# A change to a kernel

A Trainium2 kernel in Tile. Each change is traced through the code before it is run; then its result is given, and at the end why.

## The inputs

From the reference program:

~~~python
kernel_name = 'mk_adj_preln_d2_adj_1024_c7a37e'
def setup_inputs(seed: int = 0):
    np.random.seed(seed)
    _w = jnp.asarray
    def _rec_inputs():
        import jax
        import jax.numpy as jnp
        _gk = jax.random.key(seed)
        x = 7.22e-05 + 1 * jax.random.normal(jax.random.fold_in(_gk, 1), (2708, 1024), jnp.float32)
        _w = (1.0 + jnp.arange(2708, dtype=jnp.float32)) ** -0.5
        _w = _w / _w.mean()
        _pij = jnp.clip(0.0118168 * _w[:, None] * _w[None, :], 0.0, 1.0)
        _a = jax.random.uniform(jax.random.fold_in(_gk, 2), (2708, 2708)) < _pij
        adj = _a.astype(jnp.int32)
        return x, adj
    x, adj = _rec_inputs()
    def _L0_gnn_setup():
        import jax, jax.numpy as jnp
        import numpy as np
        N, D, O = (8192, 1024, 1024)
        key = jax.random.key(seed)
        ks = jax.random.split(key, 6)
        s = 1.0 / np.sqrt(D)
        x = jax.random.normal(ks[0], (N, D), dtype=jnp.float32)
        adj = jax.random.randint(ks[1], (N, N), 0, 2, dtype=jnp.int32)
        Wf = jax.random.normal(ks[2], (D, D), dtype=jnp.float32) * s
        Wg = jax.random.normal(ks[3], (D, D), dtype=jnp.float32) * s
        W = jax.random.normal(ks[4], (D, O), dtype=jnp.float32) * s
        bf = jnp.zeros((D,), dtype=jnp.float32)
        bg = jnp.zeros((D,), dtype=jnp.float32)
        bW = jnp.zeros((O,), dtype=jnp.float32)
        return {'x': x, 'adj': adj, 'Wf': Wf, 'bf': bf, 'Wg': Wg, 'bg': bg, 'W': W, 'bW': bW}
    _L0_gnn_all = _L0_gnn_setup()
    _L0_gnn_in = {k: v for k, v in _L0_gnn_all.items() if k in ('Wf', 'bf', 'Wg', 'bg', 'W', 'bW', )}
    del _L0_gnn_all
    def _L1_gnn_setup():
        import jax, jax.numpy as jnp
        import numpy as np
        N = 8192
        F_IN = 1024
        F_OUT = 1024
        ALPHA = 0.2
        NEG_INF = -9000000000000000.0
        key = jax.random.key(seed)
        k0, k1, k2, k3, k4 = jax.random.split(key, 5)
        input = jax.random.normal(k0, (N, F_IN), dtype=jnp.float32)
        W = jax.random.normal(k1, (F_IN, F_OUT), dtype=jnp.float32) * np.sqrt(2.0 / (F_IN + F_OUT)).astype(np.float32)
        a1 = jax.random.normal(k2, (F_OUT, 1), dtype=jnp.float32) * 0.05
        a2 = jax.random.normal(k3, (F_OUT, 1), dtype=jnp.float32) * 0.05
        adj = jax.random.randint(k4, (N, N), 0, 2, dtype=jnp.int32)
        return {'input': input, 'adj': adj, 'W': W, 'a1': a1, 'a2': a2}
    _L1_gnn_all = _L1_gnn_setup()
    _L1_gnn_in = {k: v for k, v in _L1_gnn_all.items() if k in ('W', 'a1', 'a2', )}
    del _L1_gnn_all
    return {
        "x": x,
        "adj": adj,
        "L0_gnn_Wf": _L0_gnn_in["Wf"],
        "L0_gnn_bf": _L0_gnn_in["bf"],
        "L0_gnn_Wg": _L0_gnn_in["Wg"],
        "L0_gnn_bg": _L0_gnn_in["bg"],
        "L0_gnn_W": _L0_gnn_in["W"],
        "L0_gnn_bW": _L0_gnn_in["bW"],
        "L1_gnn_W": _L1_gnn_in["W"],
        "L1_gnn_a1": _L1_gnn_in["a1"],
        "L1_gnn_a2": _L1_gnn_in["a2"],
    }
~~~

## The kernel

This version passes the check below. Parts that the changes do not touch are left out, as marked.

~~~python
from contextlib import ExitStack
import concourse.bass as bass
import concourse.tile as tile
from concourse import mybir
from concourse.masks import make_identity
from concourse._compat import with_exitstack
FP = mybir.dt.float32
BF = mybir.dt.bfloat16
I32 = mybir.dt.int32
AF = mybir.ActivationFunctionType
OP = mybir.AluOpType
AX = mybir.AxisListType
BIG = 2.0 ** 100
EPS = 1e-5
ALPHA = 0.2
P = 128
W = 512
B32 = 32
M1, M5, M6, M7, M3, M2, M4 = range(7)
BY_SCORES = (M1, M6, M5, M2, M7, M3, M4)
class InOrder:
    class Engine:
        def __init__(self, owner, engine):
            self.owner, self.engine = owner, engine
        def __getattr__(self, name):
            f = getattr(self.engine, name)
            def issue(*a, **k):
                i = f(*a, **k)
                return self.owner.tc.keep_in_program_order(i) if self.owner.hold else i
            return issue
    def __init__(self, tc):
        self.tc, self.nc, self.hold = tc, tc.nc, False
        self.vector = self.Engine(self, tc.nc.vector)
    def __getattr__(self, name):
        return getattr(self.nc, name)
# ... lines 36 to 51 left out
):
    nc = InOrder(tc)
    N, D = x.shape
    NC = D // P
    NH = NC // 2
    NP = N // W
    NM = P // 2
    NY = N - NP * W - P
    assert NP == 5 and 0 < NY <= B32 and NY % 2 == 0
    width = [W + NM, W + NM, W + NY, W, W]
    base = [sum(width[:p]) for p in range(NP)]
    F = W // P
    MONO, TINY = F * NP, F * NP + 1
    NT = TINY + 1
# ... lines 66 to 68 left out
    places = [[(slice(0, P), start_of_tile(t))] for t in range(MONO)]
    places.append([(slice(0, NM), base[0] + W), (slice(NM, P), base[1] + W)])
    places.append([(slice(B32 * g, B32 * g + NY), base[2] + W) for g in range(P // B32)])
    pieces = [[(t, P) for t in full(p)] + ([(MONO, NM), (MONO, NM), (TINY, NY)][p:p + 1] if p < 3 else [])
              for p in range(NP)]
    first_col = [sum(len(q) for q in pieces[:p]) for p in range(NP)]
    NCOL = sum(len(q) for q in pieces)
    HALF = first_col[1] + F
    col_of = {t: first_col[p] + i for p in reversed(range(NP)) for i, (t, _) in enumerate(pieces[p])}
    pairs = [(t, t + 1) for t in range(0, MONO, 2)]
    NQ = len(pairs)
    pair_of = {t: (t // 2, t % 2) for t in range(MONO)}
    LEFT = NQ
    units = pairs + [(MONO, TINY)]
    order_of_units = [(q, k) for k in range(2) for q in range(NQ)] + [(LEFT, 0), (LEFT, 1)]
    WX, HX = width[0], width[0] // 2
    consts = ctx.enter_context(tc.tile_pool(name="consts", bufs=1))
    slots = ctx.enter_context(tc.tile_pool(name="slots", bufs=54))
    strm = ctx.enter_context(tc.tile_pool(name="strm", bufs=12))
    gts = ctx.enter_context(tc.tile_pool(name="gts", bufs=1))
    stats = ctx.enter_context(tc.tile_pool(name="stats", bufs=4))
    psum = ctx.enter_context(tc.tile_pool(name="psum", bufs=8, space=bass.MemoryType.PSUM))
    dram = ctx.enter_context(tc.tile_pool(name="dram", bufs=1, space=bass.MemoryType.DRAM))
    def slot(name, shape=(P, WX), dt=FP):
        return slots.tile(list(shape), dt, tag="slot", name=name)
    def stream(name, shape=(P, D), dt=FP):
        return strm.tile(list(shape), dt, tag="strm", name=name)
    def in_16(o, i):
        n = o.shape[0]
        k = n // 16 * 16
        return [(o, i)] if n in (k, 1) or not k or i.shape[0] != n else [(o[:k], i[:k]), (o[k:], i[k:])]
    def load(o, i):
        for a, b in in_16(o, i):
            tc.keep_in_program_order(nc.sync.dma_start(a, b))
    def store(o, i):
        for a, b in in_16(o, i):
            nc.gpsimd.dma_start(a, b)
    def bank(name, shape=(P, W), dt=FP):
        return psum.tile(list(shape), dt, tag="bank", name=name)
    def both(name):
        return [gts.tile([P, NH * WX], FP, tag=f"gt{e}", name=f"{name}{e}") for e in range(2)]
    hs_d = [dram.tile([P, 8, NH, P], FP, name=f"hs_d{q}") for q in range(NQ)]
    groups = [[q, q + 1] for q in range(0, NQ, 2)]
    group_of = {q: (i, j) for i, g in enumerate(groups) for j, q in enumerate(g)}
    assert sorted(group_of) == list(range(NQ))
    hg_d = [[dram.tile([P, 7, len(g), W], FP, name=f"hg{l}_d{i}") for i, g in enumerate(groups)] for l in range(2)]
    hsl_d = dram.tile([P, 2, NH, P], FP, name="hsl_d")
    hgl_d = [dram.tile([P, 2, W + P], FP, name=f"hgl{l}_d") for l in range(2)]
    md_d = dram.tile([P, 7, NH, W], FP, name="md_d")
    wt_d = [dram.tile([P, 4, NH, W], FP, name=f"wt{l}_d") for l in range(2)]
    mk_d = [dram.tile([P, NQ + 1, 2, width[p]], BF, name=f"mk_d{p}") for p in range(NP)]
    x1_d = [dram.tile([P if t < TINY else NY, D], FP, name=f"x1_d{t}") for t in range(NT)]
    ident = consts.tile([P, P], FP, name="ident")
    make_identity(nc, ident)
    identb = consts.tile([P, P], BF, name="identb")
    nc.vector.tensor_copy(identb, ident)
    eps = consts.tile([P, 1], FP, name="eps")
    nc.vector.memset(eps, EPS)
    ones = consts.tile([P, P], FP, name="ones")
    nc.vector.memset(ones, 1.0)
    tinyT = consts.tile([P, 2, NH, B32], FP, name="tinyT")
    picks = []
    for name, gs in (("pick_lo", (0, 1)), ("pick_hi", (0, 2, 3))):
        t = consts.tile([P, P], FP, name=name)
        cols = lambda g: ident[:, B32 * g:B32 * (g + 1)]
        nc.gpsimd.tensor_tensor(t[:, :B32], cols(gs[0]), cols(gs[1]), OP.add)
        for g in gs[2:]:
            nc.gpsimd.tensor_tensor(t[:, :B32], t[:, :B32], cols(g), OP.add)
        for g in range(1, P // B32):
            nc.gpsimd.tensor_copy(t[:, B32 * g:B32 * (g + 1)], t[:, :B32])
        picks.append(t)
    carry = consts.tile([P, 2, NH, P], FP, name="carry")
    flip = [0]
    def copy(o, i):
        flip[0] ^= 1
        (nc.vector.tensor_copy if flip[0] else nc.scalar.copy)(o, i)
    later, credit = [], [0.0]
    def put(us, go, fetch=None, takes_psum=False, ready=None):
        later.append([us, fetch, go, takes_psum, ready])
    def one():
        for it in later[:2]:
            if it[1]:
                it[1]()
                it[1] = None
        us, _, go = later.pop(0)[:3]
        go()
        return us
    def behind(us, psum_free=False):
        credit[0] = min(credit[0] + us, 2 * us)
        while later and credit[0] > 0 and (psum_free or not later[0][3]) and (not later[0][4] or later[0][4]()):
            credit[0] -= one()
    def flush():
        while later:
            one()
    wab = [consts.tile([P, D], FP, name=f"wab{k}") for k in range(2)]
    def row_to_all(v, t):
        load(t, bass.AP(tensor=v.tensor, offset=v.offset, ap=[[0, P], [1, D]]))
        return t
    junk = consts.tile([P, W], BF, name="junk")
    def dot(o, a, b, more=0.0):
        n = o.shape[0]
        part = stats.tile([P, 2], FP, name="part")
        for e in range(2):
            nc.vector.scalar_tensor_tensor(junk[:n], a[e], 1.0, b[e], op0=OP.mult, op1=OP.mult, accum_out=part[:n, e:e + 1])
        nc.vector.scalar_tensor_tensor(o, part[:n, 0:1], more, part[:n, 1:2], op0=OP.add, op1=OP.add)
    def halves(t):
        return [t[:, e * W:(e + 1) * W] for e in range(2)]
    def row_halves(name, from_stream=False):
        return halves(stream(name)) if from_stream else [slot(name)[:, :W] for _ in range(2)]
    def spread(o, cols):
        at = 0
        for g in range(0, len(cols), 4):
            ps = bank("sp_ps")
            w = 0
            for cl in cols[g:g + 4]:
                n = cl.shape[0]
                nc.tensor.transpose(ps[:, w:w + n], cl.to_broadcast([n, P]), ident[:n, :n])
                w += n
            copy(o[:, at:at + w], ps[:, :w])
            at += w
    def add(o, a, b):
        nc.vector.tensor_tensor(o, a, b, OP.add)
    def sub(o, a, b):
        nc.vector.tensor_tensor(o, a, b, OP.subtract)
    def columns_of(p, col):
        return [col[:n, i:i + 1] for i, (_, n) in enumerate(pieces[p])]
    def load_rows_of(t, o, a):
        for e in range(2):
            if t == TINY:
                nc.gpsimd.memset(o[e], 0.0)
            for ps, r in places[t]:
                load(o[e][ps], a[r:r + ps.stop - ps.start, e * W:(e + 1) * W])
    def by_quarters(a, r, e):
        return [(slice(B32 * g, B32 * g + NY), a[r:r + NY, e * W + g * P:e * W + (g + 1) * P]) for g in range(P // B32)]
    of_rows = {}
    def moments(t):
        n = t[0].shape[0]
        st = stats.tile([P, 2, 6], FP, name="bn")
        for e in range(2):
            nc.vector.bn_stats(st[:n, e], t[e])
        mv = stats.tile([P, 2], FP, name="mv")
        nc.vector.bn_aggr(mv[:n], st[:n].rearrange("p a b -> p (a b)"))
        rs = stats.tile([P, 2], FP, name="rs")
        nc.scalar.activation(rs[:n, :1], mv[:n, 1:2], AF.Sqrt, bias=eps[:n])
        of_rows[id(t)] = mv, rs
    def normalize(t, into=None):
        n = t[0].shape[0]
        if id(t) not in of_rows:
            moments(t)
        mv, rs = of_rows.pop(id(t))
        nc.vector.reciprocal(rs[:n, :1], rs[:n, :1])
        nc.vector.tensor_scalar(rs[:n, 1:], mv[:n, :1], rs[:n, :1], -1.0, op0=OP.mult, op1=OP.mult)
        for e in range(2):
            nc.scalar.activation((into or t)[e], t[e], AF.Relu, bias=rs[:n, 1:], scale=rs[:n, :1])
    def left_h(l, hm, ht):
        for e in range(2):
            store(hgl_d[l][:, e, :W], hm[e])
            for d in range(NH):
                g = slice(B32 * d, B32 * (d + 1))
                store(hgl_d[l][g, e, W:], ht[e][g, d * P:(d + 1) * P])
    def pair_h(l, q, ha, hb):
        n = P
        on = nc.vector if l else nc.gpsimd
        g1, g2 = stream("g1", (P, 2, W)), stream("g2", (P, 2, W))
        s1, s2, s3, s4 = g1[:n, 0], g1[:n, 1], g2[:n, 0], g2[:n, 1]
        on.tensor_tensor(s1, ha[1], hb[1], OP.add)
        on.tensor_tensor(s2, s1, ha[0], OP.subtract)
        on.tensor_tensor(s3, ha[0], ha[1], OP.subtract)
        on.tensor_tensor(s4, hb[0], s2, OP.subtract)
        i, j = group_of[q]
        for m, h in ((M1, ha[0]), (M2, hb[0]), (M4, hb[1])):
            store(hg_d[l][i][:n, m, j], h)
        store(hg_d[l][i][:n, M5:M6 + 1, j], g1[:n])
        store(hg_d[l][i][:n, M7:M3 + 1, j], g2[:n])
    u = consts.tile([P, NC], FP, name="u")
    v = consts.tile([P, NC], FP, name="v")
    c0 = consts.tile([P, 1], FP, name="c0")
    r_ = consts.tile([P, NCOL], FP, name="r")
    vb = [None, None]
    made, turned_tiles = set(), set()
    def make_pairs():
        xs, hT = {}, {}
        def fetch(q):
            xs[q] = []
            for t in units[q]:
                xs[q].append(row_halves("x"))
                load_rows_of(t, xs[q][-1], x)
        def norms(q):
            for k in range(2):
                normalize(xs[q][k])
        def rows(q):
            left_h(0, *xs[q]) if q == LEFT else pair_h(0, q, *xs[q])
        def turned(q, k, e):
            t = units[q][k]
            ps = bank("h_ps", (P, NH, P))
            for c in range(NH):
                nc.tensor.transpose(ps[:, c, :], xs[q][k][e][:, c * P:(c + 1) * P], ident)
            for i, (s, n) in enumerate(pieces[0]):
                if s == t:
                    o = first_h[e].rearrange("p (c i) -> p c i", c=NH)[:, :, i * P:i * P + n]
                    nc.vector.tensor_copy(o, ps[:, :, :n])
            return ps
        def transposes(q):
            if q == LEFT:
                two = stream("hsl", (P, 2, NH, P))
                for e in range(2):
                    nc.scalar.copy(two[:, e], turned(q, 0, e))
                    nc.scalar.copy(tinyT[:, e], turned(q, 1, e)[:, :, :B32])
                store(hsl_d.rearrange("p e c j -> p (e c j)"), two.rearrange("p e c j -> p (e c j)"))
            else:
                ts = [stream("hsT", (P, 2, NH, P)) for _ in range(4)]
                hT[q] = ts, lambda i: ts[i // 2][:, i % 2]
                for k, e, i in ((0, 0, 0), (0, 1, 3), (1, 0, 7), (1, 1, 6)):
                    nc.scalar.copy(hT[q][1](i), turned(q, k, e))
            turned_tiles.update(units[q])
        def sums(q):
            if q == LEFT:
                return
            ts, i = hT.pop(q)
            at = {m: i(k) for k, m in enumerate(BY_SCORES)}
            add(at[M5], i(7), at[M4])
            sub(at[M6], at[M5], at[M1])
            sub(at[M7], at[M1], i(7))
            sub(at[M3], at[M2], at[M6])
            for g, t in enumerate(ts):
                store(hs_d[q][:, 2 * g:2 * g + 2].rearrange("p m c j -> p (m c j)"), t.rearrange("p m c j -> p (m c j)"))
        def dots(q):
            for k, t in enumerate(units[q]):
                c = col_of[t]
                dot(r_[:, c:c + 1], xs[q][k], [vb[e][:, :W] for e in range(2)], c0)
                if t == MONO:
                    nc.gpsimd.dma_start(r_[:NM, HALF:HALF + 1], r_[NM:, c:c + 1])
        def drop(q, what):
            seen.setdefault(q, set()).add(what)
            if len(seen[q]) == 2:
                xs.pop(q)
        def last(q):
            sums(q)
            drop(q, "sums")
            made.add(q)
        def bias(q):
            dots(q)
            drop(q, "dots")
        seen = {}
        put_norms = lambda q: put(4.2, lambda: norms(q), lambda: fetch(q))
        put_rows = lambda q: put(0.5, lambda: rows(q))
        put_dots = lambda q: put(3.2, lambda: bias(q), ready=lambda: vb[0] is not None)
        todo = [0, 1, LEFT] + list(range(2, NQ))
        put_norms(todo[0])
        for i, q in enumerate(todo):
            if i + 1 < len(todo):
                put_norms(todo[i + 1])
            put_rows(q)
            put(0.5, lambda q=q: transposes(q), takes_psum=True)
            if i > 1:
                put_dots(q)
            put(2.7 if q != LEFT else 0.0, lambda q=q: last(q))
            if i == 1:
                put_dots(todo[0])
                put_dots(todo[1])
    def make_until(q):
        while min(q, NQ - 1) not in made:
            one()
    def load_rows(w, c, name):
        t = stream(name)
        load(t, w[c * P:(c + 1) * P, :])
        return t
    wgT, wfT, M, m_left = [None, None], {}, {}, {}
    def fetch_wg(b):
        return [load_rows(wg, 4 * b + i, "wg") for i in range(4)]
    def transposed_wg(b, ws):
        wgT[b] = [slot(f"wgT{c}_{b}")[:, :W] for c in range(NC)]
        turn = lambda ps, c, i: nc.tensor.transpose(ps[:, i * P:(i + 1) * P], ws[i][:, c * P:(c + 1) * P], ident)
        if b == 0:
            ps = [bank("wT_ps") for _ in range(NC)]
# ... lines 344 to 354 left out
    def bias_of_g(i, ws):
        dot(u[:, i:i + 1], halves(ws[i % 4]), halves(bfb))
    def transposed_wf(a):
        wt = rows_of_wf.pop(a)
        wfT[a] = [slot(f"wfT{a}_{e}", (P, NH, P)) for e in range(2)]
        for e in range(2):
            ps = bank("wT_ps", (P, NH, P))
            for c in range(NH):
                nc.tensor.transpose(ps[:, c, :], wt[:, e * W + c * P:e * W + (c + 1) * P], ident)
            nc.scalar.copy(wfT[a][e], ps)
        dot(v[:, a:a + 1], halves(wt), halves(bgb))
    def side_of_q(m, k, s):
        m_left[m, k] = s
        store(md_d[:, m, k, :], s)
    def half_row_of_M(a, b):
        ps = bank("M_ps")
        for c in range(NC):
            nc.tensor.matmul(ps, wfT[a][c // NH][:, c % NH, :], wgT[b][c], start=(c == 0), stop=(c == NC - 1))
        M[a, b] = slot(f"M{a}_{b}")[:, :W]
        nc.scalar.copy(M[a, b], ps)
        if b == 0:
            side_of_q(M1 if a < NH else M2, a % NH, M[a, b])
    def left_of_q(k):
        a11, a12, a21, a22 = M.pop((k, 0)), M.pop((k + NH, 0)), M.pop((k, 1)), M.pop((k + NH, 1))
        s1, s2, s4 = (slot(f"ms{i}")[:, :W] for i in range(3))
        add(s1, a21, a22)
        side_of_q(M5, k, s1)
        sub(s2, s1, a11)
        side_of_q(M6, k, s2)
        sub(s4, a12, s2)
        side_of_q(M3, k, s4)
        sub(a21, a11, a21)
        side_of_q(M7, k, a21)
        side_of_q(M4, k, a22)
# ... lines 389 to 394 left out
    later[0][1]()
    later[0][1] = None
    bfb = row_to_all(bf, wab[0])
    transposed_wg(0, ws)
# ... lines 399 to 407 left out
            for g in range(2):
                spread(vb[g][:, :W], [v[:, 4 * g + j:4 * g + j + 1] for j in range(4)])
            ws = fetch_wg(1)
        bias_of_g(a, ws)
        if a == NH + 2:
            transposed_wg(1, ws)
        behind(2.0 if a < NH else 5.0, True)
    for k in range(NH):
        for a in (k, k + NH):
            half_row_of_M(a, 1)
            wfT.pop(a)
            behind(5.5, True)
        left_of_q(k)
    while not turned_tiles.issuperset(t for t, _ in pieces[0]):
        one()
    def accumulate(left, right, K, h, order, then, evict, name, prepare={}, rate=0.0, by_k=False, more={}):
        acc = {}
        at = {M1: "x", M2: "x", M5: "y", M3: "y", M6: "z", M7: "z", M4: "v" if by_k else "z"}
        for m in order:
            start = at[m] not in acc
            if start:
                acc[at[m]] = [bank(f"{name}{at[m]}{d}") for d in range(NH)]
            ps = [t[:, :h] for t in acc[at[m]]]
            for k, d in ([(k, d) for k in range(K) for d in range(NH)] if by_k else
                         [(k, d) for d in range(NH) for k in range(K)]):
                nc.tensor.matmul(ps[d], left(m, k, d), right(m, k), start=(start and k == 0),
                                 stop=(k == K - 1 and m not in more), skip_group_check=True)
                if by_k and d == NH - 1 and k % 3 == 2:
                    behind(rate)
                if by_k and d == NH - 1 and k == K // 2 and (m, k) in more:
                    more[m, k]()
                if not by_k and k == K - 1:
                    evict[m](d, ps[d])
                    behind(rate)
            if by_k:
                if m in more:
                    more[m](ps)
                for d in range(NH):
                    evict[m](d, ps[d])
                behind(rate)
            if m in prepare:
                prepare[m]()
            if m in then:
                then[m]()
    def in_pairs(name):
        return [slot(f"{name}_{g}", (P, 2, HX)) for g in range(2)]
    def project_q(p, then={}):
        w = width[p]
        h = w // 2
        R = first_h if p == 0 else both("hT")
        lo, hi = (t.rearrange("p (c i) -> p c i", c=NH) for t in R)
        o = 0
        for t, n in pieces[p]:
            if p == 0:
                break
            for e, side in enumerate((lo, hi)):
                s = side[:, :, o:o + n]
                if t == TINY:
                    nc.scalar.copy(s, tinyT[:, e, :, :NY])
                elif t == MONO:
                    load(s, hsl_d[:, e, :, NM:])
                else:
# ... lines 470 to 476 left out
        def second():
            for g in range(2):
                sub(lo[:, 2 * g:2 * g + 2, :h], hi[:, 2 * g:2 * g + 2, h:w], T1[g][:, :, :h])
        def fourth():
            sub(hi[:, :, :h], hi[:, :, :h], lo[:, :, :h])
        B = [in_pairs(f"B{m}") for m in range(7)]
        m1, m15, u2 = in_pairs("m1"), in_pairs("m15"), in_pairs("u2")
        part = lambda t, d: t[d // 2][:, d % 2, :h]
        L = {}
        def left(m, k, d):
            if m not in L:
                L.clear()
                if p == 0:
                    L[m] = [m_left.pop((m, k)) for k in range(NH)]
                else:
                    two = [stream(f"md{m}", (P, 2, W)) for _ in range(2)]
                    for g in range(2):
                        load(two[g], md_d[:, m, 2 * g:2 * g + 2, :])
                    L[m] = [two[k // 2][:, k % 2] for k in range(NH)]
            return L[m][k][:, d * P:(d + 1) * P]
        def right(m, k):
            return {M1: lo[:, k, :h], M2: hi[:, k, :h], M3: hi[:, k, h:w], M5: T1[k // 2][:, k % 2, :h],
                    M6: lo[:, k, :h], M7: lo[:, k, h:w], M4: hi[:, k, :h]}[m]
        def plus(o, a, bias, b):
            nc.vector.scalar_tensor_tensor(o, a, bias, b, op0=OP.add, op1=OP.add)
        def sides(m):
            for g in range(2):
                i = lambda t: t[g][:, :, :h]
                if m == M3:
                    sub(i(B[M5]), i(u2), i(B[M1]))
                elif m == M7:
                    sub(i(B[M6]), i(B[M3]), i(B[M5]))
                    sub(i(B[M7]), i(B[M3]), i(u2))
                else:
                    sub(i(B[M4]), i(B[M2]), i(B[M6]))
# ... lines 512 to 529 left out
        def fetch(q):
            a = stream("adj_i", (P, k4, 2, P), I32)
            b = slot("adj_t", (P, 2, P), I32) if tail else None
            raw[q] = a, b
            body = adj[r0:r0 + k4 * P].rearrange("(i p) j -> p i j", p=P)
            last = adj[r0 + k4 * P:r0 + w]
            if q < LEFT:
                j0 = start_of_tile(pairs[q][0])
                load(a.rearrange("p i k j -> p i (k j)"), body[:, :, j0:j0 + 2 * P])
                if tail:
                    load(b[:tail].rearrange("p k j -> p (k j)"), last[:, j0:j0 + 2 * P])
                return
            for k, at, j, n in ((0, 0, base[0] + W, NM), (0, NM, base[1] + W, NM), (1, 0, base[2] + W, NY)):
                load(a[:, :, k, at:at + n], body[:, :, j:j + n])
                if tail:
                    load(b[:tail, k, at:at + n], last[:, j:j + n])
        def negate(o, i):
            nc.vector.tensor_scalar(o, i, 0.0, -BIG, op0=OP.is_le, op1=OP.mult)
# ... lines 548 to 579 left out
    def first_masks(p, step):
        fetch, convert, turn = makers[p]
        if step == 0:
            fetch(0)
            fetch(1)
        elif step == 1:
            convert(0)
        else:
            turn(0)
    def load_mask(p, q, k):
        mt = slot("maskl", (P, WX), BF)
        w = width[p]
        load(mt[:, :w], mk_d[p][:, q, k, :])
        return mt
    def column_max(p, acc, between=None):
        m = stats.tile([P, 5], FP, name="mcol")
# ... lines 596 to 608 left out
    def inverse_sums(p, acc):
        w = width[p]
        r = slot("rr")
        for o in range(0, w, w // 2):
            ps = bank("sum_ps")[:, :w // 2]
            nc.tensor.matmul(ps, ones, acc[:, o:o + w // 2], start=True, stop=True)
            nc.vector.reciprocal(r[:, o:o + w // 2], ps)
        return r
    exps, LAG = [0], 2
    def exps_until(n):
        while exps[0] < n:
            one()
    def total(p, sm, s, n, start):
        w = width[p]
        if start:
            nc.vector.tensor_copy(sm[:, :w], s[:, :w])
        else:
            add(sm[:n, :w], sm[:n, :w], s[:n, :w])
    def aggregate(l, p, S, sm, then={}, rate=3.0):
# ... lines 628 to 637 left out
        def second():
            exps_until(2 * NQ + 2 + LAG)
            for q in range(NQ):
                sub(wa_(q)[:, hi], wb_(q)[:, hi], wa_(q)[:, hi])
            for q in range(NQ):
                sub(wa_(q)[:, lo], wb_(q)[:, hi], t1(q))
        def fourth():
            for q in range(NQ):
                sub(wb_(q)[:, lo], wb_(q)[:, lo], wa_(q)[:, lo])
        hc = {}
        def left(m, q, d):
            i, j = group_of[q]
            if (m, i) not in hc:
                hc[m, i] = stream("hc", (P, 2, W))
                load(hc[m, i], hg_d[l][i][:, m])
            return hc[m, i][:, j, d * P:(d + 1) * P]
        def left_over(ps, e, s, start=False):
            two = stream("hl", (P, W + P))
            load(two, hgl_d[l][:, e])
            for d in range(NH):
                nc.tensor.matmul(ps[d], two[:, d * P:(d + 1) * P], S[MONO][:, s], start=start, stop=False,
                                 skip_group_check=True)
            for d in range(NH):
                g = slice(B32 * d, B32 * d + NY)
                nc.tensor.matmul(ps[d], two[g, W:], S[TINY][g, s], start=False, stop=True, skip_group_check=True)
        def into_m15():
            ps = [bank(f"gw{d}")[:, :h] for d in range(NH)]
            left_over(ps, 1, hi, True)
            for d in range(NH):
                add(get("m15", d), ps[d], get("m15", d))
        def right(m, q):
            if m == M5:
                return t1(q)
            s = wa_(q) if m in (M1, M6, M7) else wb_(q)
            return s[:, hi if m in (M3, M7) else lo]
        G = [None, None]
        tmp = {}
        part = lambda t, d: t[d // 2][:, d % 2, :h]
        def g(e, d, s):
            if G[0] is None:
                G[:] = both("gT")
            return G[e].rearrange("p (c i) -> p c i", c=NH)[:, d, s]
        def get(name, d):
            if name not in tmp:
                tmp[name] = in_pairs(name)
            return part(tmp[name], d)
# ... lines 684 to 691 left out
        of = lambda e, s: G[e].rearrange("p (c i) -> p c i", c=NH)[:, :, s]
        by = lambda s, k: inverse[0][:, s].rearrange("p (o i) -> p o i", o=1).to_broadcast([P, NH, k])
        def scale():
            for e, s, k in ((0, slice(0, w), w), (1, hi, h)):
                nc.gpsimd.tensor_tensor(of(e, s), of(e, s), by(s, k), OP.mult)
# ... lines 697 to 703 left out
    def right_of_W(l, k, los, his):
        b11, b12, b21, b22 = los[:, :W], los[:, W:], his[:, :W], his[:, W:]
        t1 = slot("wT1")[:, :W]
        sub(t1, b12, b11)
        sub(b12, b22, b12)
        sub(b22, b22, t1)
        sub(b21, b21, b22)
        for i, s in enumerate((t1, b22, b12, b21)):
            store(wt_d[l][:, i, k, :], s)
    def load_W(l, m):
        ts = [stream("w", (P, 2, W)) for _ in range(2)]
        for g, t in enumerate(ts):
            if m in (M1, M2, M3):
                r, c = (2 * g * P, 0) if m == M1 else ((2 * g + NH) * P, 0 if m == M2 else W)
                load(t, w_in[l][r:r + 2 * P, c:c + W].rearrange("(k p) o -> p k o", p=P))
            else:
                load(t, wt_d[l][:, {M5: 0, M6: 1, M7: 2, M4: 3}[m], 2 * g:2 * g + 2, :])
        return [ts[k // 2][:, k % 2] for k in range(NH)]
    def project(l, p, G, finish, then={}, by_pair=False, rate=2.0):
        col = lambda i: [t[:, :, i * P:(i + 1) * P] for t in G]
        todo = [(full(p)[i], full(p)[i + 1], col(i), col(i + 1)) for i in range(0, F, 2)]
# ... lines 725 to 734 left out
        lefts = []
# ... lines 736 to 764 left out
        copy1 = nc.vector.tensor_copy if by_pair and l == 0 else nc.scalar.copy
        for group, left in (zip([[t] for t in todo], [[t] for t in lefts]) if by_pair else [(todo, lefts)]):
            acc, tmp = {}, {}
            for m in (M1, M2, M5, M6, M3, M7, M4):
                start = m in (M1, M5, M6)
                w_ = ws.pop(m) if m in ws else load_W(l, m)
                which = "x" if m in (M1, M2) else "y" if m in (M5, M3) else "z"
                for i, (ta, tb, _, _) in enumerate(group):
# ... lines 773 to 782 left out
                    if m == M1:
                        copy1(t(M1), ps)
                    elif m == M2:
                        finish(ta, 0, ps)
                    elif o is None:
                        add(t(m), ps, t(M1))
                    elif join is None:
                        add(t(o), ps, t(o))
                        finish(tb if m != M3 else ta, 0 if m == M4 else 1, t(o))
                    else:
                        finish(tb if m != M3 else ta, 0 if m == M4 else 1, ps)
                    if join and m == M6:
                        join(tb, 1, t(M5))
                        join(ta, 1, t(M6))
                        join(tb, 0, t(M1))
                    behind(rate)
                if other and m in (M1, M2, M5, M3):
                    for_other(m, w_)
                if m in then:
                    then.pop(m)()
    wa = consts.tile([P, 2, NC], FP, name="wa")
    f = [consts.tile([P, n], FP, name=f"f{k}") for k, n in enumerate((NCOL, NT))]
    f2s = consts.tile([P, NT], FP, name="f2s")
    for k in range(2):
        nc.vector.memset(f[k], 0.0)
    def prepare_W():
        ab, rows = [], {}
        def fetch(l, k):
            if l == 1 and not ab:
                for k2, a in enumerate((a1, a2)):
                    row_to_all(a, wab[k2])
                ab.extend(halves(t) for t in wab)
            rows[l, k] = [load_rows(w_in[l], c, "w_rows") for c in (k, k + NH)]
        def go(l, k):
            two = rows.pop((l, k))
            if l == 1:
                for i, c in enumerate((k, k + NH)):
                    for j in range(2):
                        dot(wa[:, j, c:c + 1], halves(two[i]), ab[j])
            right_of_W(l, k, *two)
        for l in range(2):
            for k in range(NH):
                put(2.7 if l == 0 else 8.0, lambda l=l, k=k: go(l, k), lambda l=l, k=k: fetch(l, k))
    def spread_wa():
        for k in range(2):
            spread(wab[k], [wa[:, k, c:c + 1] for c in range(NC)])
    known = set()
    mx = [None] * NP
    def once(q, k):
        return NY if units[q][k] == TINY else P
    def raise_max(p, q, k, mk):
        w, n = width[p], once(q, k)
        if mx[p] is None:
            mx[p] = slot(f"mx{p}")
            nc.gpsimd.memset(mx[p], -2 * BIG)
        t = units[q][k]
        nc.vector.scalar_tensor_tensor(mx[p][:n, :w], mk[:n], f[1][:n, t:t + 1], mx[p][:n, :w], op0=OP.add, op1=OP.max)
    def put_max(p, q):
        for k in range(2):
            mk = []
            put(0.7, lambda k=k, mk=mk: raise_max(p, q, k, mk[0][:, :width[p]]),
                lambda k=k, mk=mk: mk.append(load_mask(p, q, k)))
    def scores(p, B):
        w = width[p]
        h = w // 2
        lo, hi = slice(0, h), slice(h, w)
        fetch, convert, turn = makers[p]
        rb = slot("rb")
        spread(rb, columns_of(p, r_[:, first_col[p]:]))
        acc = slot("acc")
        S = [None] * NT
        rate = (0.6, 1.0, 0.65, 0.65, 0.65)[p]
        lefts = {}
        def product(q, m, ps, start):
            n, i = P, BY_SCORES.index(m)
            if i % 2 == 0:
                t = stream("As", (P, 2, NH, P))
                lefts[q] = t
                k = min(2, 7 - i)
                load(t[:, :k].rearrange("p m c j -> p (m c j)"),
                     hs_d[q][:, i:i + k].rearrange("p m c j -> p (m c j)"))
            for c in range(NH):
                nc.tensor.matmul(ps[:n, :h], lefts[q][:, i % 2, c, :n], B[m][c // 2][:, c % 2, :h],
                                 start=(start and c == 0), stop=(c == NH - 1), skip_group_check=True)
        def finish(q, s, k):
            n, mk = once(q, k), mk_sb[p, q]
            nc.vector.scalar_tensor_tensor(s[:, :w], s[:, :w], 0.0, mk[:, k, :w], op0=OP.max, op1=OP.add)
            if q == 0 and k == 0:
                nc.vector.tensor_copy(acc[:, :w], s[:, :w])
            else:
                nc.vector.tensor_tensor(acc[:n, :w], acc[:n, :w], s[:n, :w], OP.max)
            if q in known:
                raise_max(p, q, k, mk[:n, k, :w])
        def last(q, sb, Z, m1):
            n = P
            product(q, M4, Z, False)
            add(sb[:n, lo], Z[:n, :h], m1[:n, lo])
            finish(q, sb, 1)
            mk_sb.pop((p, q))
            behind(rate, True)
        nc.hold = True
        left_over = None
        for q in range(NQ):
            n = P
            make_until(q + 2)
            if q + 2 <= LEFT:
                fetch(q + 2)
            sa, sb = slot("Sa"), slot("Sb")
            S[pairs[q][0]], S[pairs[q][1]] = sa, sb
            X, Y, Z = (bank(f"s{k}") for k in "xyz")
            m1, t = slot("sm1"), slot("st")
            product(q, M1, X, True)
            for s in (lo, hi):
                add(m1[:n, s], X[:n, :h], rb[:n, s])
            if left_over:
                left_over()
            product(q, M6, Z, True)
            add(t[:n, lo], Z[:n, :h], m1[:n, hi])
            behind(rate, True)
            product(q, M5, Y, True)
            add(t[:n, hi], Y[:n, :h], m1[:n, hi])
            if q + 1 <= LEFT:
                convert(q + 1)
            behind(rate, True)
            product(q, M2, X, False)
            add(sa[:n, lo], X[:n, :h], rb[:n, lo])
            behind(rate, True)
            product(q, M7, Z, False)
            add(sb[:n, hi], Z[:n, :h], t[:n, hi])
            behind(rate, True)
            product(q, M3, Y, False)
            add(sa[:n, hi], Y[:n, :h], t[:n, lo])
            finish(q, sa, 0)
            if q + 1 <= LEFT:
                turn(q + 1)
            behind(2 * rate, True)
            left_over = lambda q=q, sb=sb, Z=Z, m1=m1: last(q, sb, Z, m1)
        sm, st = slot("Sa"), slot("Sb")
        S[MONO], S[TINY] = sm, st
        X, Y, Z = (bank(f"s{k}") for k in "xyz")
# ... lines 923 to 925 left out
        def part(ps, e, m, start):
            for c in range(NH):
                nc.tensor.matmul(ps[:, :h], t[:, e, c], B[m][c // 2][:, c % 2, :h], start=(start and c == 0),
                                 stop=(c == NH - 1), skip_group_check=True)
# ... lines 930 to 932 left out
        for c in range(NH):
            for g, (e, m) in enumerate(((0, M1), (1, M2), (0, M5), (1, M3))):
                nc.tensor.matmul(Z[B32 * g:B32 * (g + 1), :h], tinyT[:, e, c], B[m][c // 2][:, c % 2, :h], start=(c == 0),
                                 stop=(c == NH - 1), skip_group_check=True)
        nc.scalar.copy(zs[:, :h], Z[:, :h])
        part(X, 1, M2, False)
        add(sm[:, lo], X[:, :h], rb[:, lo])
        behind(rate, True)
        part(Y, 0, M5, True)
        part(Y, 1, M3, False)
        add(sm[:, hi], Y[:, :h], m1[:, hi])
        finish(LEFT, sm, 0)
        for s, pick in zip((lo, hi), picks):
            V = bank("sv")
            nc.tensor.matmul(V[:, :h], pick, zs[:, :h], start=True, stop=True)
            add(st[:, s], V[:, :h], rb[:, s])
        finish(LEFT, st, 1)
        mk_sb.pop((p, LEFT))
        behind(rate, True)
        nc.hold = False
        return S, acc
    def softmax(p, S, m):
# ... lines 955 to 957 left out
        def step(q, k):
            s = S[units[q][k]]
            sub(s[:, :w], s[:, :w], mb[:, :w])
            nc.scalar.activation(s[:, :w], s[:, :w], AF.Exp)
        order = order_of_units
        exps[0] = 0
        def go(i):
            if i < len(order):
                step(*order[i])
            if i >= LAG:
                q, k = order[i - LAG]
                total(p, sm, S[units[q][k]], once(q, k), i == LAG)
            exps[0] += 1
        later[:0] = [[1.4, None, (lambda i=i: go(i)), False, None] for i in range(len(order) + LAG)]
        return sm
    def shifts1(p, between=None):
# ... lines 974 to 976 left out
        z, m, c, d = (stats.tile([P, 5], FP, name=nm)[:, :k] for nm in ("z", "m1", "none", "m2"))
# ... lines 978 to 987 left out
    def rows_done(t, xt):
        done_rows[t] = xt
        def dots(k):
            c = t if k else col_of[t]
            dot(f[k][:, c:c + 1], done_rows[t], halves(wab[k]))
            if k == 1:
                nc.vector.tensor_scalar(f2s[:, t:t + 1], f[1][:, t:t + 1], ALPHA, None, op0=OP.mult)
            elif t == MONO:
                nc.gpsimd.dma_start(f[0][:NM, HALF:HALF + 1], f[0][NM:, c:c + 1])
# ... lines 997 to 999 left out
        if panel_of[t] == NP - 1:
            done_rows[t] = row_halves("h_last")
            normalize(xt, done_rows[t])
            if whole and q == NQ - 1:
                tc.keep_in_program_order(nc.scalar.activation(stats.tile([P, 1], FP, name="warm"), eps, AF.Exp))
# ... lines 1005 to 1015 left out
        def met():
            known.add(q)
            for p in range(NP):
                if generated[p] > q:
                    put_max(p, q)
# ... lines 1021 to 1030 left out
    def halves_of_tiny(name):
        t = slot(name)[:, :2 * P].rearrange("p (e j) -> p e j", e=2)
        nc.gpsimd.memset(t, 0.0)
        return [t[:, e] for e in range(2)]
    def bias_of_W(o, n, k):
        return bass.AP(tensor=bw.tensor, offset=bw.offset + o, ap=[[0, n], [1, k]])
    def finish0(p):
        xs, seen = {}, {}
        def start(ts):
            for t in ts:
                if p == NP - 1:
# ... lines 1042 to 1054 left out
        def go(t, e, c):
            add(xs[t][e], c, xs[t][e])
            if t == TINY:
                for ps, o in by_quarters(x1_d[t], 0, e):
                    store(o, xs[t][e][ps])
            else:
                store(x1_d[t][:, e * W:(e + 1) * W], xs[t][e])
            seen[t] = seen.get(t, 0) + 1
            if seen[t] == 2 and t == TINY:
                put(0.5, lambda: rows_of_tiny())
            elif seen[t] == 2:
                rows_done(t, xs[t])
        def rows_of_tiny():
            xs[TINY] = row_halves("x_res")
            for e in range(2):
                nc.gpsimd.memset(xs[TINY][e], 0.0)
                for ps, _ in places[TINY]:
                    nc.gpsimd.dma_start(xs[TINY][e][ps], x1_d[TINY][:, e * W:(e + 1) * W])
            rows_done(TINY, xs[TINY])
        def join(t, e, c):
            add(xs[t][e], xs[t][e], c)
# ... lines 1076 to 1078 left out
    before, spreaded = {}, []
# ... lines 1080 to 1082 left out
        def go(q, mk):
            n, t = P, pairs[q][0]
            before[t] = slot("P")
            s = before[t][:n, :w]
            nc.scalar.activation(s, f1b[:n, :w], AF.Identity, bias=f2s[:n, t:t + 1], scale=ALPHA)
            nc.vector.scalar_tensor_tensor(s, f1b[:n, :w], f[1][:n, t:t + 1], s, op0=OP.add, op1=OP.max)
            add(s, s, mk[0][:n, :w])
# ... lines 1090 to 1094 left out
    def take_max(p):
        got["m"] = column_max(p, got["acc"])
    def take_softmax(p):
        got["sm"] = softmax(p, got["S"], got["m"])
    B = project_q(0, {M1: lambda: first_masks(0, 0), M2: lambda: first_masks(0, 1), M7: lambda: first_masks(0, 2)})
    G = {}
    for p in range(NP):
        got["S"], got["acc"] = scores(p, B)
        generated[p] = NQ + 1
        S = got["S"]
        hooks = {M1: lambda p=p: take_max(p), M2: lambda p=p: take_softmax(p)}
        if p + 1 < NP:
            B = project_q(p + 1, hooks)
# ... lines 1108 to 1125 left out
    def weights1(p, z, m, shift):
        w = width[p]
        ub, vb1, sm = slot("ub"), slot("vb1"), slot("sm")
        def spreads():
            spread(ub, columns_of(p, z))
            spread(vb1, columns_of(p, m))
# ... lines 1132 to 1136 left out
        S = [None] * NT
# ... lines 1138 to 1169 left out
    def finish1(p):
        xs = {}
        def start(ts):
            for t in ts:
                if t == TINY:
                    xs[t] = halves_of_tiny("x1_res")
                    for e in range(2):
                        for ps, i in by_quarters(x1_d[t], 0, e):
                            load(xs[t][e][ps], i)
                    continue
                xs[t] = row_halves("x1_res", p < NP - 1)
                for e in range(2):
                    load(xs[t][e], x1_d[t][:, e * W:(e + 1) * W])
        def go(t, e, c):
            o = slot("o")[:, :c.shape[1]]
            nc.scalar.activation(o, c, AF.Relu)
            add(xs[t][e], xs[t][e], o)
            if t == TINY:
                for ps, to in by_quarters(out, places[t][0][1], e):
                    store(to, xs[t][e][ps])
                return
            for ps, r in places[t]:
                store(out[r:r + ps.stop - ps.start, e * W:(e + 1) * W], xs[t][e][ps])
        return start, None, go
    def take_shifts(p):
        flush()
        got["zm"] = shifts1(p)
    def take_weights(p):
        got["P"] = weights1(p, *got["zm"])
# ... lines 1199 to 1206 left out
_INS = ["x", "adj", "L0_gnn_Wf", "L0_gnn_bf", "L0_gnn_Wg", "L0_gnn_bg", "L0_gnn_W", "L0_gnn_bW",
        "L1_gnn_W", "L1_gnn_a1", "L1_gnn_a2"]
_OUTS = [((2708, 1024), "float32")]
def kernel(**inputs):
# ... lines 1211 to 1217 left out
    for name in _INS:
        a = _np.ascontiguousarray(inputs[name])
        arrays[f"in_{name}_dram"] = a
        args.append(nc.dram_tensor(f"in_{name}_dram", a.shape, _mybir.dt.from_np(a.dtype), kind="ExternalInput").ap())
    for i, (shape, dtype) in enumerate(_OUTS):
        dt = _mybir.dt.from_np(_np.dtype(dtype))
        args.append(nc.dram_tensor(f"out_{i}_dram", shape, dt, kind="ExternalOutput").ap())
# ... lines 1225 to 1230 left out
~~~

## The check

Each version is built for the chip and then run in the instruction-level simulator with its race detector on. The run must end, and the outputs must be finite and agree with the reference within bounds. A version can fail by a data race, a semaphore race, a deadlock, NaN or inf, wrong values, a read of memory that it has not written, or a refusal by the build. The simulator fills memory that was never written with NaN and refuses most reads of bytes that still belong to an earlier tile. Tile gives a tile its slot at its first write; tiles of one tag take their slots in the order in which the code first writes them, while other ready work may be reordered; a deadlock over slots is found when the kernel is built. The race detector takes semaphore waits and drains, with what follows from them, as order. Queue order serves between TensorE's matmuls and transposes, except in the row-tile case below; on another engine it does not order a compute instruction's write after an earlier compute instruction's read, whatever the distance. It also counts as data races, when nothing orders them, two engines on one PSUM bank and 32-partition quadrant, reads included; two matmuls from different row tiles of one tiling mode into one bank and quadrant; and two Pool instructions in which different Q7 cores both read or both write the same 16 partitions, the cores being counted from each operand's start partition. A wait on an engine's compute instruction covers its earlier compute instructions. Most reads of SBUF or PSUM bytes last written under another tensor's name are refused, padding included.

## Change 1, to the kernel above

~~~diff
--- before.py
+++ after.py
@@ -127,16 +127,6 @@
     ones = consts.tile([P, P], FP, name="ones")
     nc.vector.memset(ones, 1.0)
     tinyT = consts.tile([P, 2, NH, B32], FP, name="tinyT")
-    picks = []
-    for name, gs in (("pick_lo", (0, 1)), ("pick_hi", (0, 2, 3))):
-        t = consts.tile([P, P], FP, name=name)
-        cols = lambda g: ident[:, B32 * g:B32 * (g + 1)]
-        nc.gpsimd.tensor_tensor(t[:, :B32], cols(gs[0]), cols(gs[1]), OP.add)
-        for g in gs[2:]:
-            nc.gpsimd.tensor_tensor(t[:, :B32], t[:, :B32], cols(g), OP.add)
-        for g in range(1, P // B32):
-            nc.gpsimd.tensor_copy(t[:, B32 * g:B32 * (g + 1)], t[:, :B32])
-        picks.append(t)
     carry = consts.tile([P, 2, NH, P], FP, name="carry")
     flip = [0]
     def copy(o, i):
@@ -245,7 +235,9 @@
     c0 = consts.tile([P, 1], FP, name="c0")
     r_ = consts.tile([P, NCOL], FP, name="r")
     vb = [None, None]
+    in_scores = [False]
     made, turned_tiles = set(), set()
+    fresh = {}
     def make_pairs():
         xs, hT = {}, {}
         def fetch(q):
@@ -285,6 +277,8 @@
             if q == LEFT:
                 return
             ts, i = hT.pop(q)
+            if in_scores[0]:
+                fresh[q] = ts
             at = {m: i(k) for k, m in enumerate(BY_SCORES)}
             add(at[M5], i(7), at[M4])
             sub(at[M6], at[M5], at[M1])
@@ -420,6 +414,16 @@
         left_of_q(k)
     while not turned_tiles.issuperset(t for t, _ in pieces[0]):
         one()
+    picks = []
+    for name, gs in (("pick_lo", (0, 1)), ("pick_hi", (0, 2, 3))):
+        t = consts.tile([P, P], FP, name=name)
+        cols = lambda g: ident[:, B32 * g:B32 * (g + 1)]
+        nc.gpsimd.tensor_tensor(t[:, :B32], cols(gs[0]), cols(gs[1]), OP.add)
+        for g in gs[2:]:
+            nc.gpsimd.tensor_tensor(t[:, :B32], t[:, :B32], cols(g), OP.add)
+        for g in range(1, P // B32):
+            nc.gpsimd.tensor_copy(t[:, B32 * g:B32 * (g + 1)], t[:, :B32])
+        picks.append(t)
     def accumulate(left, right, K, h, order, then, evict, name, prepare={}, rate=0.0, by_k=False, more={}):
         acc = {}
         at = {M1: "x", M2: "x", M5: "y", M3: "y", M6: "z", M7: "z", M4: "v" if by_k else "z"}
@@ -851,11 +855,13 @@
         spread(rb, columns_of(p, r_[:, first_col[p]:]))
         acc = slot("acc")
         S = [None] * NT
-        rate = (0.6, 1.0, 0.65, 0.65, 0.65)[p]
+        rates = (0.6, 1.0, 0.65, 0.65, 0.65)
         lefts = {}
         def product(q, m, ps, start):
             n, i = P, BY_SCORES.index(m)
-            if i % 2 == 0:
+            if q in fresh:
+                lefts[q] = fresh[q][i // 2]
+            elif i % 2 == 0:
                 t = stream("As", (P, 2, NH, P))
                 lefts[q] = t
                 k = min(2, 7 - i)
@@ -879,12 +885,14 @@
             add(sb[:n, lo], Z[:n, :h], m1[:n, lo])
             finish(q, sb, 1)
             mk_sb.pop((p, q))
+            fresh.pop(q, None)
             behind(rate, True)
-        nc.hold = True
+        nc.hold = in_scores[0] = True
         left_over = None
         for q in range(NQ):
             n = P
-            make_until(q + 2)
+            make_until(q + 1)
+            rate = 1.7 if NQ - 1 not in made else rates[p]
             if q + 2 <= LEFT:
                 fetch(q + 2)
             sa, sb = slot("Sa"), slot("Sb")
~~~

### Trace

1. The diff, hunk by hunk.
- Hunk 1 removes the `picks` block from its early place: two [128,128] `consts` tiles and their Pool adds and copies.
- Hunk 2 adds the Python state `in_scores = [False]` and `fresh = {}`.
- Hunk 3, in `sums(q)`, keeps the four `hsT` stream tiles of pair q in `fresh[q]` if `in_scores[0]` is set. The tag is "strm".
- Hunk 4 puts the `picks` block back after the M phase, before `accumulate`.
- Hunk 5 turns `rate` into the tuple `rates`. `product` takes `fresh[q][i // 2]` instead of a stream tile "As" loaded from `hs_d[q]`.
- Hunk 6 has `last` pop `fresh[q]`, sets `in_scores[0]` with `nc.hold`, replaces `make_until(q + 2)` by `make_until(q + 1)`, and sets `rate` to 1.7 until pair NQ-1 is made.

2. Moved `picks`. Does any use precede the new place? The only printed read is `zip((lo, hi), picks)` in `scores`, which runs after the block. The tiles are all in SBUF, and all 128 columns are written: 0:32 by the adds, the rest by the copies. Every operand starts at partition 0 on 128 partitions, so each Q7 core reads and writes its own 16 partitions. `ident` is written in full by `make_identity`. Closed.

3. Layout of a fresh tile. `hT[q] = ts, lambda i: ts[i // 2][:, i % 2]`, and `sums` stores tile g to `hs_d[q][:, 2g:2g+2]`. The old load read `hs_d[q][:, i:i+k]` for even i, so block i is tile i//2, index i%2. `product` keeps the index `lefts[q][:, i % 2, c, :n]`. M1 is i=0, M6 is 1, M5 is 2, M2 is 3, M7 is 4, M3 is 5 and M4 is 6. Blocks 0, 3, 6 and 7 are written by the transposes' copies; 2, 1, 4 and 5 by `sums`, with M3 reading M6 after M6 is written. The values agree and every byte read is written under that tile's name.

4. Can the status of q flip between `product(q, M1)` and `product(q, M4)`? `make_until(q + 1)` makes q before its first product, and q is made once. `fresh.pop(q, None)` stands after `product(q, M4, Z, False)` in `last`. The choice is stable. `make_until` uses `min(q, NQ - 1)`, so trip 9 ends as well.

5. The held tiles. `strm` has `bufs=12` and one tag "strm"; a fresh pair occupies 4 slots from `transposes(q)` until the matmuls of `product(q, M4)`, which are issued in trip q+1. Three fresh pairs fill the pool. Do three ever live at once, while an earlier trip still needs "As"? That depends on how many pairs are made before `scores(0)` starts.

6. Queue costs in `make_pairs`, NQ=10, order 0, 1, LEFT, 2, ..., 9. Norms cost 4.2, rows 0.5, transposes 0.5, dots 3.2 and sums 2.7. Cumulative cost at which each `last` is done: pair 0 at 12.1, pair 1 at 20.0. D0 and D1 bring 26.4, and LEFT ends at 34.8. Pair 2 ends at 45.9, pair 3 at 57.0, pair 4 at 68.1, pair 5 at 79.2, pair 6 at 90.3, pair 7 at 101.4.

7. Credit before the scores. The printed M-phase calls are `behind(2.0 if a < NH else 5.0, True)` for eight a, 28 in all, and `behind(5.5, True)` eight times, 44. The sum is 72, so about pair 4 is made and the norms of pair 6 are run. Lines 389-394 and 399-407 are left out and may add some. The gate `ready=lambda: vb[0] is not None` stops the queue at 20.0 until `vb[0]` exists. If that comes shortly before a=4, at most 20 + 64 = 84 is reached, which is pair 5. The `while not turned_tiles...` loop needs only units 0, 1 and LEFT and adds nothing.

8. Could `project_q(0)` push further? Its rate is in left-out lines, but `accumulate` calls `behind(rate)` without `psum_free`, and `behind` stops at `not later[0][3]`. Each transposes item has `takes_psum=True`, so the queue stops at the next one and no further pair is made. The start is therefore pair 4 or 5 as last made.

9. Trips of `scores(0)` with pair 4 made and the norms of pair 6 done. The rate is 1.7 since 9 is not made. One trip gives four calls of 1.7 and one of 3.4, which is 10.2; later trips add 1.7 for `last`, 11.9 in all. A pair costs 11.1.
- Trip 0: transposes, dots and sums of 5 (6.4), then the norms of 7. `fresh[5]` holds 4 slots. Products of pair 0 use "As" loads.
- Trip 1: the sums of 6, then the norms of 8. `fresh[6]`, 8 slots held.
- Trip 2: the same for 7. `fresh[7]`, 12 slots held.
- Trip 3: `3 in fresh` is false, so `product(3, M1)` takes `t = stream("As", ...)` and its `load` needs a slot.
With pair 5 as the start, `fresh` is 6, 7, 8 by trip 2 and trip 3 meets the same state.

10. Can one of the twelve slots be released before trip 3's "As"? The tiles of pair 5 are last read by `product(5, M4)`, in `left_over` of trip 6; those of 6 and 7 later still. Could the matmuls of pair 5 be reordered ahead of pair 3? Their banks come from the one tag "bank" and are first written in code order, after the banks X, Y, Z of trips 3 and 4. Bank X of trip 3 is first written by the matmul that reads "As". Further, `nc.hold` keeps VectorE work in program order, so the adds that free later banks stay behind those of trip 3. The cycle is: "As" of trip 3 waits for a slot of pair 5, 6 or 7; that slot waits for products of trip 5 or later; those wait for trip 3.

11. Does an error in the estimate undo this? Were pair 6 the last made, `fresh` would be 7, 8, 9, still 12 slots before trip 7, and "As" of an earlier trip would meet the full pool. With pair 2 or 3 as the start, the third fresh pair is held by trip 2 or 3, before the first fresh product, or the next `hsT` set and g1, g2 press on the same slots. Only with pair 7 made beforehand, cumulative 101.4, would 4 slots stay free. The printed credit falls about 30 short of that.

12. Remaining places. The store of `ts` to `hs_d[q]` and the matmuls both only read the tiles, so no hazard arises between them. `make_until(q + 1)` leaves `dots(q)` before `last(q)` in the queue for q >= 2, but the `spread(rb, ...)` for panel 0 uses columns of tiles 0..3 and MONO only, whose units are done earlier. For p >= 1 `fresh` is empty and `rates[p]` equals the old value. No race or value fault is found.

13. Weighing. The moved `picks` and the index mapping hold. The one fault is slot exhaustion: three fresh pairs fill the 12 slots of "strm" while an earlier pair's "As" load still has to get one. It rests on the count of pairs made before the scores, where left-out lines leave some room. The forecast is a deadlock over slots, found when the kernel is built.

Verdict before the run: it deadlocks (chance of passing: 20 in 100).

### Result

The version deadlocked.

~~~text
DeadlockException: Deadlock detected!
Tile mcol_10814 (needed by I-10815, InstMemset from kernel.py::28) is waiting for a slot of tag 'mcol' (without tag= or offset=, a tile's tag is its name) of pool 'stats' (bufs=4); all of that tag's slots are held by mcol_2795, mcol_4991, mcol_7074, mcol_9188.
Tile adj_i_1920 (needed by I-1922, InstDMACopy from kernel.py::102) is waiting for a slot of tag 'strm' of pool 'strm' (bufs=12); all of that tag's slots are held by adj_i_1756, hsT_1589, hsT_1590, hsT_1591, hsT_1592, hsT_1720, hsT_1721, hsT_1722, hsT_1723, hsT_1884, hsT_1885, hsT_1887.
If the tiles on a line above must be live at the same time, raise bufs= for their tag or give some of them another tag.
  line 1233, in kernel: with _tile.TileContext(nc) as tc:
~~~

## Trying a fix

Steps 9 to 11 found this exhaustion of `strm`. The line for `adj_i_1920` shows the twelve slots: `adj_i_1756`, eight tiles of two `hsT` sets and three of a third, `hsT_1884`, `hsT_1885` and `hsT_1887`. Retention in `fresh` needs a bound that leaves room for the streams.

~~~diff
--- before.py
+++ after.py
@@ -278,6 +278,6 @@
                 return
             ts, i = hT.pop(q)
-            if in_scores[0]:
-                fresh[q] = ts
+            if in_scores[0] and not fresh:
+                fresh[q] = ts[:3]
             at = {m: i(k) for k, m in enumerate(BY_SCORES)}
             add(at[M5], i(7), at[M4])
@@ -860,5 +860,5 @@
         def product(q, m, ps, start):
             n, i = P, BY_SCORES.index(m)
-            if q in fresh:
+            if q in fresh and i < 6:
                 lefts[q] = fresh[q][i // 2]
             elif i % 2 == 0:
~~~

One pair now keeps three tiles, blocks 0 to 5; M4, block 6, is loaded from `hs_d`. In code order the worst printed count is three kept, four `hsT`, two `adj_i`, and either two `As`, or one `As` with two `w_rows`: 11 or 12 of 12. The `mcol` wait should vanish with it. Left-out stream tiles, the place where `prepare_W` is called, and pressure on `slot` remain the risks. Chance of passing: 79 in 100.

The patched version passed the check.

The run confirms that the bound clears both waits for the check; the patched version was not run on a chip. The patch cures the fault. It gives up direct reads for pairs made while `fresh` is occupied, and for M4 of the retained pair. On the schedule of step 9, pair 5 would occupy `fresh` until trip 6, so it alone would be read directly. The room for two `w_rows` guessed at the left-out call of `prepare_W`. Holding three tiles rather than four was not tested alone.

## Why change 1 failed

The deciding rule comes from the check: one tag's tiles are first written in code order, so when all of that tag's slots are held and the release of each needs work behind a waiting tile, none comes free. `fresh` kept `hsT` tiles for products of later trips, and the `As` tiles of the trips before them come after `adj_i_1920` in code order. Before the change, `hsT` tiles were released after the stores to `hs_d`, and short-lived `As` tiles were loaded again.

On a chip. The build stops while the instructions are being ordered, so no program exists and nothing reaches a chip.

The trace in hindsight. The forecast was right. Steps 5, 9 and 10 decided it, apart from the details below: unused `hsT` sets, with one `adj_i`, fill "strm" before an earlier trip can proceed.

Step 9 is false in "`fresh[7]`, 12 slots held": at the stop the `hsT` tiles hold 11 slots and `adj_i_1756` the twelfth. The trace never counted `adj_i`, though `fetch` draws it from `stream`. Step 13 repeats the count in "three fresh pairs fill the 12 slots".

Step 5 is false in "occupies 4 slots from `transposes(q)`": `transposes` writes blocks 0, 3, 6 and 7, which lie in three of the four tiles. The third tile is first written in `sums` and takes its slot only there. The end of that span, and "The tiles of pair 5 are last read by `product(5, M4)`" in step 10, are false too: M4 reads only the fourth tile, and the other three are last read by the products M6, M2 and M3 of trip q. Those products still come too late to help.

Step 10 is false in '"As" of trip 3 waits for a slot': the tile reported waiting is `adj_i_1920`, from a fetch issued before its trip's first product. The message names no pair or trip.

Steps 7 to 9 rested on the printed credit calls and an estimated starting pair. The result settles that too few pairs were made beforehand, not which ones. The recounted costs (72, 68.1, 10.2, 11.1) hold.

To carry over. When a change keeps streamed tiles alive for a later direct read, count every tile of that tag, prefetches included, against `bufs`, and check how many sets the background queue can make before the first set is consumed.
